# A change to a kernel

A Trainium2 kernel in raw Bass. Each change is traced through the code before it is run; then its result is given, and at the end why.

## The inputs

From the reference program:

~~~python
kernel_name = 'mk_adj_preln_d1_adj_r2_1c3452'
~~~

The reference program's inputs, by name, type and shape:

~~~text
x: float32 [2048, 256]
adj: int32 [2048, 2048]
nodemask: int32 [2048]
L0_gnn_h_target: float32 [2048, 256]
L0_gnn_ln1_scale: float32 [256]
L0_gnn_ln1_bias: float32 [256]
L0_gnn_Wq: float32 [256, 256]
L0_gnn_bq: float32 [256]
L0_gnn_Wk: float32 [256, 256]
L0_gnn_bk: float32 [256]
L0_gnn_Wv: float32 [256, 256]
L0_gnn_bv: float32 [256]
L0_gnn_Wo: float32 [256, 256]
L0_gnn_bo: float32 [256]
L0_gnn_ln2_scale: float32 [256]
L0_gnn_ln2_bias: float32 [256]
L0_gnn_W1: float32 [256, 1024]
L0_gnn_W2: float32 [1024, 256]
~~~

## The kernel

This version passes the check below. Parts that the changes do not touch are left out, as marked.

~~~python
from contextlib import ExitStack
import concourse.bass as bass
from concourse import mybir
F32 = mybir.dt.float32
F32R = mybir.dt.float32r
BF16 = mybir.dt.bfloat16
I32 = mybir.dt.int32
U32 = mybir.dt.uint32
U16 = mybir.dt.uint16
ACT = mybir.ActivationFunctionType
ALU = mybir.AluOpType
AX_X = mybir.AxisListType.X
P = 128
HEADS = 8
HD = 32
EPS = 1e-5
MASKED = -(2.0 ** 100)
HALF_EDGE = 8128.0
FLOOR = 1e-30
LIMIT = 2.0e17
CHUNK = 512
TILES = CHUNK // P
RING = 12
SLOTS = 3
RSQRT_GUESS = 0x5F3759DF
NEWTON = 3
WARM = 2
HALF = 2
def graph_attention(nc, x, adj, nodemask, h_target, ln1_scale, ln1_bias, Wq, bq, Wk, bk, Wv, bv, Wo, bo,
                    ln2_scale, ln2_bias, W1, W2, out):
    S, D = x.shape
    FF = W1.shape[1]
    NCH = S // CHUNK
    ST = S // P
    DC = D // P
    FC = FF // P
    GROUPS = D // P
    PER = P // HD
    PAIRS = PER // 2
    GT = GROUPS * ST
    NT = NCH * GT
    QSCALE = float(HD) ** -0.5
    LAST = NCH - 1
    ADDED = [0, 1, 3, 5, 7, 9, 11, 13]
    TAKEN = [i for i in range(ST) if i not in ADDED]
    OPS = (len(ADDED) - 1) * PAIRS
    def place(k):
        return k // GT, k % GT // ST, k % ST
    def added_through(k, pair):
        c, g, i = place(k)
        return (c * GROUPS + g) * OPS + max(ADDED.index(i) - 1, 0) * PAIRS + pair + 1
# ... lines 52 to 55 left out
    sums_saved = nc.dram_tensor("sums_saved", [HEADS, S], F32).ap()
    inverse_saved = nc.dram_tensor("inverse_saved", [HEADS, S], F32).ap()
    k_hi_saved = nc.dram_tensor("k_hi_saved", [P, GROUPS, S], F32).ap()
    k_lo_saved = nc.dram_tensor("k_lo_saved", [P, GROUPS, S], F32).ap()
    q_hi_saved = nc.dram_tensor("q_hi_saved", [P, GROUPS, S], F32).ap()
    q_lo_saved = nc.dram_tensor("q_lo_saved", [P, GROUPS, S], F32).ap()
    v_saved = nc.dram_tensor("v_saved", [P, ST, D], F32).ap()
    ht_saved = nc.dram_tensor("ht_saved", [P, ST, D], F32).ap()
    PACK = CHUNK * HEADS // P
    with ExitStack() as ctx:
        def sb(name, shape, dt, scope=ctx):
            return scope.enter_context(nc.sbuf_tensor(name, shape, dt))
        def sem(name):
            return ctx.enter_context(nc.semaphore(name))
        slot = [ctx.enter_context(nc.psum_tensor(f"slot{i}", [P, 2, CHUNK], F32)) for i in range(SLOTS)]
        acc = ctx.enter_context(nc.psum_tensor("acc", [P, 2, CHUNK], F32))
        slot4 = [s[:].rearrange("p a (b c) -> p (a b) c", c=D) for s in slot]
        acc4 = acc[:].rearrange("p a (b c) -> p (a b) c", c=D)
        VECTORS = (ln1_scale, ln1_bias, bk, bq, ln2_scale, ln2_bias, bv)
        NV = DC * len(VECTORS) + ST
# ... lines 76 to 81 left out
        nodes = sb("nodes", [P, ST], F32)
        qbias = sb("qbias", [P, GROUPS], F32)
        warm = sb("warm", [P, 1], F32)
        stats = sb("stats", [P, TILES, 6], F32)
        moments = sb("moments", [P, ST, 2], F32)
        second = sb("second", [P, TILES, 2], F32)
        second_t = sb("second_t", [P, TILES, 2], F32)
        shift = sb("shift", [P, ST, 1], F32)
        spread = sb("spread", [P, ST, 1], F32)
        newton = sb("newton", [P, TILES, 1], F32)
        rstd = sb("rstd", [P, ST, 1], F32)
        shift_t = sb("shift_t", [P, ST, 1], F32)
        spread_t = sb("spread_t", [P, ST, 1], F32)
        rstd_t = sb("rstd_t", [P, ST, 1], F32)
        largest = sb("largest", [P, 2], F32)
        largest_all = sb("largest_all", [P, 1], F32)
        largest_one = sb("largest_one", [1, 1], F32)
        flag = sb("flag", [1, 1], I32)
        row_index = sb("row_index", [P, ST], U32)
        sums = sb("sums", [P, NCH, PACK], F32)
        inverses = sb("inverses", [P, NCH, PACK], F32)
        wo = sb("wo", [P, DC, D], F32)
        gamma1_row = sb("gamma1_row", [P, D], F32)
        rest_row = sb("rest_row", [P, D], F32)
        inverse = sb("inverse", [P, GROUPS, CHUNK], F32)
        htn = sb("htn", [P, ST, D], F32)
        with ExitStack() as late:
            w1_lo = sb("w1_lo", [P, DC, FF], F32R, late)
            w2_lo = sb("w2_lo", [P, FC, D], F32R, late)
        maskT = sb("maskT", [P, 2, ST, CHUNK], BF16)
        att = ctx.enter_context(ExitStack())
        with ExitStack() as late:
            g_hi = sb("g_hi", [P, FC, CHUNK], F32R, late)
            g_lo = sb("g_lo", [P, FC, CHUNK], F32R, late)
            xr = sb("xr", [P, TILES, D], F32, late)
            out_T = sb("out_T", [P, DC, CHUNK], F32, late)
            g_full = sb("g_full", [P, 2, CHUNK], F32, late)
            result = sb("result", [P, TILES, D], F32, late)
        k_hi = sb("k_hi", [P, GROUPS, S], F32R, att)
        k_lo = sb("k_lo", [P, GROUPS, S], F32R, att)
        V = sb("V", [P, ST, D], F32, att)
        with ExitStack() as late:
            w1_hi = sb("w1_hi", [P, DC, FF], F32R, late)
            w2_hi = sb("w2_hi", [P, FC, D], F32R, late)
        q_hi, q_lo = [None, None], [None, None]
        q_hi[0] = sb("q_hi0", [P, GROUPS, CHUNK], F32R, att)
        q_lo[0] = sb("q_lo0", [P, GROUPS, CHUNK], F32R, att)
        adj_raw = sb("adj_raw", [P, 2, S], BF16, att)
        q_hi[1] = sb("q_hi1", [P, GROUPS, CHUNK], F32R, att)
        q_lo[1] = sb("q_lo1", [P, GROUPS, CHUNK], F32R, att)
        with ExitStack() as early:
            xs = sb("xs", [P, ST, D], F32, early)
            masked_beta = sb("masked_beta", [P, DC, S], F32, early)
            hsT = [sb(f"hsT{i}", [P, DC, CHUNK], F32, early) for i in range(2)]
            wk = sb("wk", [P, DC, D], F32, early)
            wv = sb("wv", [P, DC, D], F32, early)
            wq = sb("wq", [P, DC, D], F32, early)
            node_row = sb("node_row", [P, S], BF16, early)
        with ExitStack() as slow:
            logits = sb("logits", [P, 2, S // 2], F32, slow)
            turned = sb("turned", [P, ST, P], F32, slow)
            slow_q_hi = sb("slow_q_hi", [P, GROUPS, P], F32R, slow)
            slow_q_lo = sb("slow_q_lo", [P, GROUPS, P], F32R, slow)
            slow_adj = sb("slow_adj", [P, 2, S // 2], BF16, slow)
            slow_max = sb("slow_max", [P, 2], F32, slow)
            slow_sum = sb("slow_sum", [P, 2], F32, slow)
            slow_context = sb("slow_context", [P, GROUPS, P], F32, slow)
            slow_w1 = sb("slow_w1", [P, DC, FF], F32, slow)
            slow_w2 = sb("slow_w2", [P, FC, D], F32, slow)
            slow_x = sb("slow_x", [P, D], F32, slow)
            slow_y = sb("slow_y", [P, D], F32, slow)
            slow_yT = sb("slow_yT", [P, DC, P], F32, slow)
            slow_hidden = sb("slow_hidden", [P, FC, P], F32, slow)
            slow_result = sb("slow_result", [P, D], F32, slow)
            slow_gamma = sb("slow_gamma", [P, D], F32, slow)
            slow_beta = sb("slow_beta", [P, D], F32, slow)
        with ExitStack() as first_group:
            q_hi_staged = [sb(f"q_hi_staged{i}", [P, GROUPS, CHUNK], F32R, first_group) for i in range(NCH - 2)]
            q_lo_staged = [sb(f"q_lo_staged{i}", [P, GROUPS, CHUNK], F32R, first_group) for i in range(NCH - 2)]
        context = sb("context", [P, GROUPS, S], F32, att)
        with ExitStack() as late:
            yT_hi = sb("yT_hi", [P, DC, CHUNK], F32R, late)
            yT_lo = sb("yT_lo", [P, DC, CHUNK], F32R, late)
            yT = [sb(f"yT{i}", [P, DC, CHUNK], F32, late) for i in range(2)]
        probs = sb("probs", [P, RING, 2, CHUNK], F32, att)
        added_up = sb("added_up", [P, PAIRS, 2, CHUNK], F32, att)
        sums_wide = sb("sums_wide", [P, CHUNK], F32, att)
        raw = maskT[:, (LAST - 1) % 2].rearrange("p i t -> p (i t)").bitcast(F32)
        w1_raw = raw[:, 0:DC * FF].rearrange("p (c n) -> p c n", c=DC)
        w2_raw = raw[:, DC * FF:DC * FF + FC * D].rearrange("p (f d) -> p f d", f=FC)
        first = maskT[:, 1].rearrange("p i t -> p (i t)").bitcast(F32)
        bv_wide = first[:, 0:DC * P].rearrange("p (c n) -> p c n", c=DC)
        bo_row = first[:, DC * P:DC * P + D]
        x_in = [sem(f"x_in{c}") for c in range(NCH)]
        x_in_half = [sem(f"x_in_half{h}") for h in range(HALF)]
        ht_in = [sem(f"ht_in{c}") for c in range(NCH)]
        wk_in = sem("wk_in")
        wv_in = sem("wv_in")
        wq_in = sem("wq_in")
        vectors_in = sem("vectors_in")
        nodes_in = sem("nodes_in")
        columns_turned = sem("columns_turned")
        columns_made = sem("columns_made")
        node_row_in = sem("node_row_in")
        made = sem("made")
        index_made = sem("index_made")
        beta_masked = sem("beta_masked")
        nodes_made = sem("nodes_made")
        row_tested = sem("row_tested")
        q_scaled = sem("q_scaled")
        norm_x = sem("norm_x")
        centred = sem("centred")
        rectified = sem("rectified")
        norm_h = sem("norm_h")
        rooted_h = sem("rooted_h")
        normed_h = sem("normed_h")
        norm_t = sem("norm_t")
        rooted_t = sem("rooted_t")
        normed_t = sem("normed_t")
# ... lines 201 to 253 left out
        widened = sem("widened")
        gelu_full = sem("gelu_full")
        gelu_hi = sem("gelu_hi")
        gelu_lo = sem("gelu_lo")
        narrowed = sem("narrowed")
        x_again = sem("x_again")
        joined = sem("joined")
        out_turned = sem("out_turned")
        warmed = sem("warmed")
        summed = sem("summed")
        stored = sem("stored")
        largest_turned = sem("largest_turned")
# ... lines 266 to 291 left out
        def rows_of(c):
            return slice(c * TILES, (c + 1) * TILES)
        def half_of(h):
            return slice(h * TILES // HALF, (h + 1) * TILES // HALF)
        def cols_of(c):
            return slice(c * CHUNK, (c + 1) * CHUNK)
        def queries_made(c):
            return (q_hi[c], q_lo[c]) if c < 2 else (q_hi_staged[c - 2], q_lo_staged[c - 2])
        PROJECTED = (acc, slot[1], slot[2], acc)
        def packed(saved, c):
            return saved[:, cols_of(c)].rearrange("h (a b) -> h a b", b=PACK)
        def row_vector(v):
            return v.rearrange("(o d) -> o d", o=1).to_broadcast([P, D])
        def load_flag(engine, name):
            engine.wait_ge(flag_made, 2)
            engine.sem_inc(gate[name], 1)
            return engine.value_load(flag[0:1, 0:1], min_val=0, max_val=1)
        ATTENDED = {0: (1, slot4[1]), 2: (2, slot4[0]), 1: (3, acc4), 3: (4, slot4[2])}
        SECOND_A = 2 * TILES + 2
        SECOND = SECOND_A + 6
        HALF_A = 2 * TILES // HALF + 2
        HALF_STEPS = HALF_A + 6
        def source_steps(c):
            return SECOND * (c - 1) + HALF * HALF_STEPS if c else 0
        TARGET_A = 2 * TILES + 1
        TARGET = TARGET_A + 5
        LN2 = 2 * TILES + 3 + 3 * NEWTON + TILES
        SLOW_MIX = 8 + 3 * NEWTON + 5
        SPLITS = 4
        SPLIT_EVERY = 5
        SPLIT_FROM = PAIRS * NT - 46
        UG = PAIRS * ST
        UC = PAIRS * GT
        @block.sync
        def _(sp):
            def turn_mask(c, t):
                n = c * TILES + t
                sp.wait_ge(adj_in[n % 2], 16 * (n // 2 + 1))
                if c == 1 and t == 0:
                    sp.wait_ge(rest_made, 2)
                if c >= 2 and t == 0:
                    sp.wait_ge(masked, UC * (c - 1))
                if n:
                    sp.wait_ge(mask_turned[(n - 1) % 2], 16 * ((n - 1) // 2 + 1))
                sp.dma_start_transpose(maskT[:, c % 2, :, t * P:(t + 1) * P], adj_raw[:, n % 2, :]
                                       ).then_inc(mask_turned[n % 2], 16)
            def store_sums(c, g):
                G = c * GROUPS + g
                sp.wait_ge(sums_out, G + 1)
                sp.dma_start(sums_saved[g * PER:(g + 1) * PER, cols_of(c)], sums_wide[0:P:HD, :]
                             ).then_inc(sums_stored, 16)
            def pack_sums(c):
                sp.wait_ge(sums_stored, 16 * GROUPS * (c + 1))
                sp.dma_start(sums[:, c, :], packed(sums_saved, c)).then_inc(sums_in, 16)
            def spread_inverse(c):
                sp.wait_ge(inverted, c + 1)
                sp.dma_start(packed(inverse_saved, c), inverses[:, c, :]).then_inc(inverses_stored, 16)
                sp.wait_ge(inverses_stored, 16 * (c + 1))
                if c:
                    sp.wait_ge(divided, GROUPS * c)
                for g in range(GROUPS):
                    heads = inverse_saved[g * PER:(g + 1) * PER, cols_of(c)]
                    sp.dma_start(inverse[:, g, :], heads[:, None, :].to_broadcast([PER, HD, CHUNK])
                                 ).then_inc(inverses_in, 16)
            def keep_queries(c):
                sp.wait_ge(q_lo_out, GROUPS * (c + 1))
                for saved, made_at in zip((q_hi_saved, q_lo_saved), queries_made(c)):
                    sp.dma_start(saved[:, :, cols_of(c)], made_at[:].bitcast(F32)).then_inc(q_kept, 16)
            def load_queries(c):
                sp.wait_ge(scored, GT * (c - 1))
                sp.wait_ge(q_kept, 32 * NCH)
                for saved, place_of in ((q_hi_saved, q_hi), (q_lo_saved, q_lo)):
                    sp.dma_start(place_of[c % 2][:].bitcast(F32), saved[:, :, cols_of(c)]).then_inc(q_again, 16)
# ... lines 365 to 414 left out
            spread_inverse(LAST)
            def store_last(ts, ds, results):
                sp.wait_ge(summed, TILES * LAST + results)
                sp.dma_start(out_rows[:, rows_of(LAST), ds][:, ts, :], result[:, ts, ds]).then_inc(stored, 16)
            for c in range(LAST):
                for half in range(2):
                    ts = slice(half * TILES // 2, (half + 1) * TILES // 2)
                    sp.wait_ge(summed, TILES * c + (half + 1) * TILES // 2)
                    sp.dma_start(out_rows[:, rows_of(c), :][:, ts, :], result[:, ts, :]).then_inc(stored, 16)
                if c == LAST - 1:
# ... lines 425 to 432 left out
            with sp.If(general):
# ... lines 434 to 441 left out
                with sp.Fori(0, ST) as j:
# ... lines 443 to 446 left out
                    for dst, src in ((slow_q_hi, q_hi_saved), (slow_q_lo, q_lo_saved)):
                        sp.dma_start(dst[:].bitcast(F32), src[:, :, bass.ds(j * P, P)]).then_inc(slow_q_in, 16)
                    sp.dma_start(slow_x[:], x_rows[:, bass.ds(j, 1), :].rearrange("p o d -> p (o d)")
                                 ).then_inc(slow_x_in, 16)
                    sp.dma_start(slow_y[:], ht_saved[:, bass.ds(j, 1), :].rearrange("p o d -> p (o d)")
                                 ).then_inc(slow_x_in, 16)
                    sp.wait_ge(slow_summed, j + 2)
                    sp.sem_inc(gate["sp"], 1)
                    sp.dma_start(out_rows[:, bass.ds(j, 1), :].rearrange("p o d -> p (o d)"), slow_result[:]
                                 ).then_inc(slow_stored, 16)
                sp.wait_ge(slow_stored, 16 * (ST + 1))
        @block.gpsimd
        def _(pool):
            def load_adj(c, t):
                n = c * TILES + t
                if n >= 2:
                    pool.wait_ge(mask_turned[n % 2], 16 * (n // 2))
                pool.dma_start(adj_raw[:, n % 2, :], adj_rows[n]).then_inc(adj_in[n % 2], 16)
# ... lines 465 to 470 left out
            pool.dma_start(node_row[:], nodemask.rearrange("(o s) -> o s", o=1).to_broadcast([P, S])
                           ).then_inc(node_row_in, 16)
            nc.gpsimd.iota(row_index[:], pattern=[[P, ST]], base=0, channel_multiplier=1).then_inc(index_made, 1)
            pool.wait_ge(x_in[2], 16)
            load_adj(0, 0)
# ... lines 476 to 481 left out
            def add_up(c, g, i, pair):
                k = (c * GROUPS + g) * ST + i
                def at(tile):
                    return probs[:, ((k - i + tile) * PAIRS + pair) % RING]
                pool.wait_ge(exped, k * PAIRS + pair + 1)
                if i == ADDED[1]:
                    if k >= ST:
                        pool.wait_ge(closed, c * GROUPS + g)
                    nc.gpsimd.tensor_tensor(added_up[:, pair], at(ADDED[0]), at(i), ALU.add).then_inc(added, 1)
                else:
                    pool.wait_ge(added, added_through(k, pair) - PAIRS)
                    nc.gpsimd.tensor_tensor(added_up[:, pair], added_up[:, pair], at(i), ALU.add).then_inc(added, 1)
            def divide(c, g):
                pool.wait_ge(inverses_in, 16 * GROUPS * (c + 1))
                pool.wait_ge(context_out, GROUPS * c + g + 1)
                cc = context[:, g, cols_of(c)]
                nc.gpsimd.tensor_tensor(cc, cc, inverse[:, g, :], ALU.mult).then_inc(divided, 1)
            wide = [P, TILES, D]
            def make_residual(c, step):
                h = htn[:, rows_of(c), :]
                if step == 0:
                    if c == 0:
                        pool.wait_ge(rest_made, 2)
                        pool.wait_ge(ht_kept, 16)
                    nc.gpsimd.tensor_tensor(h, h, gamma1_row[:, None, :].to_broadcast(wide), ALU.mult
                                            ).then_inc(residual, 1)
                else:
                    pool.wait_ge(residual, 2 * c + 1)
                    nc.gpsimd.tensor_tensor(h, h, rest_row[:, None, :].to_broadcast(wide), ALU.add
                                            ).then_inc(residual, 1)
            for c in range(NCH):
                for g in range(GROUPS):
                    for i in ADDED[1:]:
                        for pair in range(PAIRS):
                            add_up(c, g, i, pair)
                        n = c + 1 + g
                        if i in (ADDED[4], ADDED[6]) and n < NCH and (c or g):
                            load_adj(n, 2 - 2 * g + (i == ADDED[6]))
                        elif i in (ADDED[4], ADDED[6]) and c == 0 and g == 0:
                            load_adj(1, 2 + (i == ADDED[6]))
                    if c and c < LAST:
                        divide(c - 1, g)
                    if c < LAST:
                        make_residual(c, g)
                    elif g == 0:
                        divide(c - 1, 0)
                        divide(c - 1, 1)
                        pool.wait_ge(w1_hi_made, SPLITS)
                        nc.gpsimd.tensor_tensor(w1_lo[:], w1_raw, w1_hi[:].bitcast(F32), ALU.subtract
                                                ).then_inc(w1_lo_made, 1)
            pool.wait_ge(y_lo_out, DC)
            make_residual(LAST, 0)
            make_residual(LAST, 1)
            pool.wait_ge(index_made, 1)
            pool.wait_ge(used, NT)
            pool.wait_ge(kept, 16 * 3)
            for c in range(NCH):
                if c:
                    pool.wait_ge(summed, TILES * c)
                for t in range(TILES):
                    n = c * TILES + t
                    pool.indirect_dma_start(
                        out=xr[:, t, :], out_offset=None, in_=x,
                        in_offset=bass.IndirectOffsetOnAxis(ap=row_index[:, n:n + 1], axis=0)).then_inc(x_again, 16)
            general = load_flag(pool, "pool")
            with pool.If(general):
                pool.wait_ge(slow_loaded, 16 * 7)
                with pool.Fori(0, ST) as j:
                    pool.wait_ge(slow_masked, j * (PAIRS * HEADS) + 1)
                    pool.sem_inc(gate["pool"], 1)
                    pool.dma_start(slow_adj[:].rearrange("p a s -> p (a s)"),
                                   adj_rows[bass.ds(j, 1)].rearrange("o p s -> (o p) s")).then_inc(slow_adj_in, 16)
        @block.scalar
        def _(act):
            for n, v in enumerate(VECTORS):
                act.dma_start(vec_rows[DC * n:DC * n + DC, :], v.rearrange("(g p) -> g p", p=P)
                              ).then_inc(vectors_in, 16)
            def rectify(ts):
                for t in ts:
                    nc.scalar.activation(xs[:, t, :], xs[:, t, :], ACT.Relu, bias=shift[:, t, :]
                                         ).then_inc(rectified, 1)
            def rectify_half(h):
                act.wait_ge(centred, h + 1)
                rectify(range(h * TILES // HALF, (h + 1) * TILES // HALF))
            def rectify_chunk(c):
                act.wait_ge(centred, HALF + c)
                rectify(range(c * TILES, (c + 1) * TILES))
            def root_of(ts):
                nc.scalar.activation(rstd[:, ts, :], spread[:, ts, :], ACT.Sqrt).then_inc(rooted_h, 1)
            def root_half(h):
                act.wait_ge(norm_h, HALF_A * (h + 1))
                root_of(half_of(h))
            def source_root(c):
                act.wait_ge(norm_h, source_steps(c) + SECOND_A)
                root_of(rows_of(c))
            def target_root(c):
                act.wait_ge(norm_t, TARGET * c + TARGET_A)
                nc.scalar.activation(rstd_t[:, rows_of(c), :], spread_t[:, rows_of(c), :], ACT.Sqrt
                                     ).then_inc(rooted_t, 1)
            def normalise(ts):
                for t in ts:
                    nc.scalar.activation(xs[:, t, :], xs[:, t, :], ACT.Identity, bias=shift[:, t, :],
                                         scale=rstd[:, t, :]).then_inc(normed_h, 1)
            def normalise_half(h):
                act.wait_ge(norm_h, HALF * HALF_A + 6 * (h + 1))
                normalise(range(h * TILES // HALF, (h + 1) * TILES // HALF))
            def normalise_source(c):
                act.wait_ge(norm_h, source_steps(c + 1))
                normalise(range(c * TILES, (c + 1) * TILES))
            def normalise_target(c):
                act.wait_ge(norm_t, TARGET * (c + 1))
                for t in range(c * TILES, (c + 1) * TILES):
                    nc.scalar.activation(htn[:, t, :], htn[:, t, :], ACT.Identity, bias=shift_t[:, t, :],
                                         scale=rstd_t[:, t, :]).then_inc(normed_t, 1)
            def keys_hi(c, groups=range(GROUPS)):
                for g in groups:
                    act.wait_ge(k_projected, GROUPS * c + g + 1)
                    nc.scalar.activation(k_hi[:, g, cols_of(c)], slot[1][:, g, :], ACT.Identity,
                                         bias=kbias[:, g:g + 1]).then_inc(k_hi_out, 1)
            def values_out(c):
                act.wait_ge(v_projected, c + 1)
                nc.scalar.copy(V[:, rows_of(c), :], slot4[2]).then_inc(v_out, 1)
            def target_affine(c):
                act.wait_ge(t_turned, c + 1)
                if c < 2:
                    act.wait_ge(v_projected, c + 3)
                else:
                    act.wait_ge(q_projected, GROUPS * (c - 1))
                for d in range(DC):
                    nc.scalar.activation(hsT[c % 2][:, d, :], (acc if c == 0 else slot[0])[:, d, :], ACT.Identity,
                                         bias=beta1[:, d:d + 1], scale=gamma1[:, d:d + 1]).then_inc(t_affine, 1)
            def queries_hi(c, groups=range(GROUPS)):
                for g in groups:
                    act.wait_ge(q_projected, GROUPS * c + g + 1)
                    nc.scalar.activation(queries_made(c)[0][:, g, :], PROJECTED[c][:, g, :],
                                         ACT.Identity, bias=qbias[:, g:g + 1]).then_inc(q_hi_out, 1)
            def mask_beta(c):
                if c == 0:
                    act.wait_ge(columns_made, 1)
                    act.wait_ge(row_tested, 1)
                for d in range(DC):
                    nc.scalar.activation(masked_beta[:, d, cols_of(c)], node_row[:, cols_of(c)], ACT.Identity,
                                         scale=beta1[:, d:d + 1]).then_inc(beta_masked, 1)
# ... lines 625 to 678 left out
            def exponentials(u):
                act.wait_ge(masked, u + 1)
                p = probs[:, u % RING]
                nc.scalar.activation(p, p, ACT.Exp).then_inc(exped, 1)
            def evacuate_context(G):
                c, g = G // GROUPS, G % GROUPS
                act.wait_ge(context_done, G + 1)
                if G == 0:
                    act.wait_ge(q_kept, 32 * NCH)
                nc.scalar.copy(context[:, g, cols_of(c)], acc[:, 0, :]).then_inc(context_out, 1)
            def evacuate_sums(G):
                act.wait_ge(closed, G + 1)
                if G:
                    act.wait_ge(sums_stored, 16 * G)
                nc.scalar.activation(sums_wide[:], acc[:, 1, :], ACT.Copy, bias=FLOOR).then_inc(sums_out, 1)
# ... lines 694 to 718 left out
            def y_affine(c):
                act.wait_ge(y_turned, c + 1)
                if c == 0:
                    act.wait_ge(w1_lo_made, 1)
                    act.wait_ge(kept, 16 * 3)
                if c >= 2:
                    act.wait_ge(joined, DC * (c - 1))
                for d in range(DC):
                    for dst in (yT_hi, yT[c % 2]):
                        nc.scalar.activation(dst[:, d, :], slot[2][:, d, :], ACT.Identity, bias=beta2_col[:, d:d + 1],
                                             scale=gamma2_col[:, d:d + 1]).then_inc(y_out, 1)
            def gelu(c):
                if c:
                    act.wait_ge(narrowed, DC * c)
                for f in range(FC):
                    n = c * FC + f
                    act.wait_ge(widened, n + 1)
                    if n >= 2:
                        act.wait_ge(gelu_lo, n - 1)
                    h = slot[f % 2][:, f // 2 % 2, :]
                    nc.scalar.activation(g_full[:, f % 2, :], h, ACT.Gelu_apprx_tanh).then_inc(gelu_full, 1)
                    nc.scalar.activation(g_hi[:, f, :], h, ACT.Gelu_apprx_tanh).then_inc(gelu_hi, 1)
# ... lines 741 to 773 left out
        def _(dve):
            def row_stats(src, t0, into, into0, signal, done, tiles=TILES):
                for t in range(tiles):
                    nc.vector.bn_stats(stats[:, t, :], src[:, t0 + t, :]).then_inc(signal, 1)
                dve.wait_ge(signal, done + tiles)
                for t in range(tiles):
                    nc.vector.bn_aggr(into[:, into0 + t, :], stats[:, t, :]).then_inc(signal, 1)
                dve.wait_ge(signal, done + 2 * tiles)
            def inverse_root(w, r, signal, done, tiles=TILES):
                step = newton[:, 0:tiles, :]
                nc.vector.reciprocal(r, r).then_inc(signal, 1)
                dve.wait_ge(signal, done + 1)
                nc.vector.tensor_tensor(step, r, r, ALU.mult).then_inc(signal, 1)
                dve.wait_ge(signal, done + 2)
                nc.vector.scalar_tensor_tensor(out=step, in0=w, scalar=-0.5, in1=step, op0=ALU.mult,
                                               op1=ALU.mult).then_inc(signal, 1)
                dve.wait_ge(signal, done + 3)
                nc.vector.scalar_tensor_tensor(out=r, in0=step, scalar=1.5, in1=r, op0=ALU.add, op1=ALU.mult
                                               ).then_inc(signal, 1)
                dve.wait_ge(signal, done + 4)
            def centre_rows(ts, done, tiles):
                row_stats(xs, ts.start, moments, ts.start, norm_x, done, tiles)
                nc.vector.tensor_scalar(shift[:, ts, :], moments[:, ts, 0:1], -1.0, None, ALU.mult
                                        ).then_inc(centred, 1)
            def centre_half(h):
                dve.wait_ge(x_in_half[h], 16)
                centre_rows(half_of(h), 2 * TILES // HALF * h, TILES // HALF)
            def centre(c):
                dve.wait_ge(x_in[c], 16)
                centre_rows(rows_of(c), 2 * TILES * c, TILES)
            def variances(ts, into0, base, tiles):
                dve.wait_ge(rectified, ts.stop)
                row_stats(xs, ts.start, second, into0, norm_h, base, tiles)
                nc.vector.tensor_scalar(spread[:, ts, :], moments[:, ts, 1:2], EPS, EPS * EPS, ALU.mult, ALU.add
                                        ).then_inc(norm_h, 1)
                dve.wait_ge(norm_h, base + 2 * tiles + 1)
                nc.vector.tensor_tensor(spread[:, ts, :], spread[:, ts, :], second[:, into0:into0 + tiles, 1:2], ALU.add
                                        ).then_inc(norm_h, 1)
            def scale_rows(ts, into0, base, tiles):
                inverse_root(spread[:, ts, :], rstd[:, ts, :], norm_h, base, tiles)
                nc.vector.tensor_tensor(rstd[:, ts, :], rstd[:, ts, :], nodes[:, ts][:, :, None], ALU.mult
                                        ).then_inc(norm_h, 1)
                dve.wait_ge(norm_h, base + 5)
                nc.vector.scalar_tensor_tensor(out=shift[:, ts, :], in0=second[:, into0:into0 + tiles, 0:1], scalar=-1.0,
                                               in1=rstd[:, ts, :], op0=ALU.mult, op1=ALU.mult).then_inc(norm_h, 1)
            def half_stats(h):
                variances(half_of(h), h * TILES // HALF, HALF_A * h, TILES // HALF)
            def half_scale(h):
                dve.wait_ge(rooted_h, h + 1)
                scale_rows(half_of(h), h * TILES // HALF, HALF * HALF_A + 6 * h, TILES // HALF)
            def source_stats(c):
                variances(rows_of(c), 0, source_steps(c), TILES)
            def source_scale(c):
                dve.wait_ge(rooted_h, HALF + c)
                scale_rows(rows_of(c), 0, source_steps(c) + SECOND_A, TILES)
            def target_stats(c):
                ts, base = rows_of(c), TARGET * c
                dve.wait_ge(ht_in[c], 16)
                row_stats(htn, c * TILES, second_t, 0, norm_t, base)
                nc.vector.tensor_scalar(spread_t[:, ts, :], second_t[:, :, 1:2], EPS, None, ALU.add
                                        ).then_inc(norm_t, 1)
            def target_scale(c):
                ts, base = rows_of(c), TARGET * c + TARGET_A
                dve.wait_ge(rooted_t, c + 1)
                inverse_root(spread_t[:, ts, :], rstd_t[:, ts, :], norm_t, base)
                nc.vector.scalar_tensor_tensor(out=shift_t[:, ts, :], in0=second_t[:, :, 0:1], scalar=-1.0,
                                               in1=rstd_t[:, ts, :], op0=ALU.mult, op1=ALU.mult).then_inc(norm_t, 1)
            def test_nodes():
                dve.wait_ge(node_row_in, 16)
                nc.vector.tensor_scalar(node_row[:], node_row[:], 1.0, None, ALU.is_equal).then_inc(row_tested, 1)
            def source_affine(c):
                dve.wait_ge(x_turned, c + 1)
                dve.wait_ge(beta_masked, DC * (c + 1))
                if c >= 2:
                    dve.wait_ge(v_projected, c - 1)
                for d in range(DC):
                    nc.vector.scalar_tensor_tensor(out=hsT[c % 2][:, d, :], in0=slot[0][:, d, :],
                                                   scalar=gamma1[:, d:d + 1], in1=masked_beta[:, d, cols_of(c)],
                                                   op0=ALU.mult, op1=ALU.add).then_inc(x_affine, 1)
            def keys_lo(c):
                for g in range(GROUPS):
                    dve.wait_ge(k_hi_out, GROUPS * c + g + 1)
                    nc.vector.scalar_tensor_tensor(out=k_lo[:, g, cols_of(c)], in0=slot[1][:, g, :],
                                                   scalar=kbias[:, g:g + 1], in1=k_hi[:, g, cols_of(c)].bitcast(F32),
                                                   op0=ALU.add, op1=ALU.subtract).then_inc(k_lo_out, 1)
            def queries_lo(c, groups=range(GROUPS)):
                hi, lo = queries_made(c)
                for g in groups:
                    dve.wait_ge(q_hi_out, GROUPS * c + g + 1)
                    nc.vector.scalar_tensor_tensor(out=lo[:, g, :], in0=PROJECTED[c][:, g, :],
                                                   scalar=qbias[:, g:g + 1], in1=hi[:, g, :].bitcast(F32),
                                                   op0=ALU.add, op1=ALU.subtract).then_inc(q_lo_out, 1)
            def add_rest():
                dve.wait_ge(rows_in, 16 * 3)
                nc.vector.tensor_tensor(rest_row[:], rest_row[:], bo_row, ALU.add).then_inc(rest_made, 1)
                dve.wait_ge(rest_made, 1)
                dve.wait_ge(rest_projected, 1)
                nc.vector.tensor_tensor(rest_row[:], rest_row[:], acc[:, 1, 0:D], ALU.add).then_inc(rest_made, 1)
# ... lines 872 to 877 left out
            dve.wait_ge(columns_made, 1)
            nc.vector.tensor_scalar(nodes[:], columns[:, NV - ST:NV], 1.0, None, ALU.is_equal).then_inc(nodes_made, 1)
            dve.wait_ge(nodes_made, 1)
            half_scale(0)
# ... lines 882 to 913 left out
            def invert(c):
                dve.wait_ge(sums_in, 16 * (c + 1))
                nc.vector.reciprocal(inverses[:, c, :], sums[:, c, :]).then_inc(inverted, 1)
# ... lines 917 to 937 left out
            def add_residual(c):
                n, src = ATTENDED[c]
                dve.wait_ge(attended, n)
                dve.wait_ge(residual, 2 * c + 2)
                y = htn[:, rows_of(c), :]
                nc.vector.tensor_tensor(y, src, y, ALU.add).then_inc(mixed, 1)
            va, ne, rs = spread[:, 0:TILES, :], newton[:], rstd[:, 0:TILES, :]
            def y_stats(c):
                dve.wait_ge(mixed, ATTENDED[c][0])
                row_stats(htn, c * TILES, second, 0, norm_y, c * LN2)
            def y_root(c):
                done = c * LN2 + 2 * TILES
                nc.vector.tensor_scalar(va, second[:, :, 1:2], EPS, None, ALU.add).then_inc(norm_y, 1)
                dve.wait_ge(norm_y, done + 1)
                nc.vector.tensor_scalar(rs.bitcast(I32), va.bitcast(I32), 1, None, ALU.arith_shift_right
                                        ).then_inc(norm_y, 1)
                dve.wait_ge(norm_y, done + 2)
                nc.vector.tensor_scalar(rs.bitcast(I32), rs.bitcast(I32), -1, RSQRT_GUESS, ALU.mult, ALU.add
                                        ).then_inc(norm_y, 1)
                dve.wait_ge(norm_y, done + 3)
                for k in range(NEWTON):
                    nc.vector.tensor_tensor(ne, rs, rs, ALU.mult).then_inc(norm_y, 1)
                    dve.wait_ge(norm_y, done + 4 + 3 * k)
                    nc.vector.scalar_tensor_tensor(out=ne, in0=va, scalar=-0.5, in1=ne, op0=ALU.mult, op1=ALU.mult
                                                   ).then_inc(norm_y, 1)
                    dve.wait_ge(norm_y, done + 5 + 3 * k)
                    nc.vector.scalar_tensor_tensor(out=rs, in0=ne, scalar=1.5, in1=rs, op0=ALU.add, op1=ALU.mult
                                                   ).then_inc(norm_y, 1)
                    dve.wait_ge(norm_y, done + 6 + 3 * k)
            def y_apply(c):
                for t in range(TILES):
                    y = htn[:, c * TILES + t, :]
                    nc.vector.tensor_scalar(y, y, second[:, t, 0:1], rs[:, t, :], ALU.subtract, ALU.mult
                                            ).then_inc(norm_y, 1)
            def turned_y_lo(c):
                for d in range(DC):
                    dve.wait_ge(y_out, 2 * (DC * c + d + 1))
                    nc.vector.tensor_tensor(yT_lo[:, d, :], yT[c % 2][:, d, :], yT_hi[:, d, :].bitcast(F32),
                                            ALU.subtract).then_inc(y_lo_out, 1)
            def split_gelu(c, f):
                dve.wait_ge(gelu_hi, c * FC + f + 1)
                nc.vector.tensor_tensor(g_lo[:, f, :], g_full[:, f % 2, :], g_hi[:, f, :].bitcast(F32),
                                        ALU.subtract).then_inc(gelu_lo, 1)
            def join(c):
                if c:
                    dve.wait_ge(out_turned, 2 * c)
                for d in range(DC):
                    dve.wait_ge(narrowed, DC * c + d + 1)
                    nc.vector.tensor_tensor(out_T[:, d, :], acc[:, d, :], yT[c % 2][:, d, :], ALU.add
                                            ).then_inc(joined, 1)
            def finish(c):
                dve.wait_ge(x_again, 16 * TILES * (c + 1))
                if c:
                    dve.wait_ge(stored, 32 * c)
                for t in range(TILES):
                    n = c * TILES + t
                    dve.wait_ge(out_turned, 2 * c + t // 2 + 1)
                    nc.vector.scalar_tensor_tensor(out=result[:, t, :], in0=acc4[:, t, :], scalar=nodes[:, n:n + 1],
                                                   in1=xr[:, t, :], op0=ALU.mult, op1=ALU.add).then_inc(summed, 1)
            def finish_last():
                def join_part(d, at, width):
                    ts = slice(at, at + width)
                    nc.vector.tensor_tensor(out_T[:, d, ts], acc[:, d, ts], yT[LAST % 2][:, d, ts], ALU.add
                                            ).then_inc(joined, 1)
                def result_part(t, d):
                    n, ds = LAST * TILES + t, slice(d * P, (d + 1) * P)
                    nc.vector.scalar_tensor_tensor(out=result[:, t, ds], in0=slot4[0][:, t, ds], scalar=nodes[:, n:n + 1],
                                                   in1=xr[:, t, ds], op0=ALU.mult, op1=ALU.add).then_inc(summed, 1)
                dve.wait_ge(out_turned, 2 * LAST)
                dve.wait_ge(narrowed, DC * LAST + 1)
                join_part(0, 0, CHUNK)
                dve.wait_ge(x_again, 16 * TILES * NCH)
                dve.wait_ge(stored, 32 * LAST)
                dve.wait_ge(out_turned, 2 * LAST + 1)
                for t in range(TILES):
                    result_part(t, 0)
                dve.wait_ge(narrowed, DC * NCH)
                for half in range(2):
                    join_part(1, half * CHUNK // 2, CHUNK // 2)
                for half in range(2):
                    dve.wait_ge(out_turned, 2 * LAST + 2 + half)
                    for t in range(half * TILES // 2, (half + 1) * TILES // 2):
                        result_part(t, 1)
            def split_second_weight():
                dve.wait_ge(w2_hi_made, SPLITS)
                nc.vector.tensor_tensor(w2_lo[:], w2_raw, w2_hi[:].bitcast(F32), ALU.subtract).then_inc(w2_lo_made, 1)
            def divide_last():
                dve.wait_ge(inverses_in, 16 * GROUPS * NCH)
                dve.wait_ge(context_out, GROUPS * NCH)
                for g in range(GROUPS):
                    cc = context[:, g, cols_of(LAST)]
                    nc.vector.tensor_tensor(cc, cc, inverse[:, g, :], ALU.mult).then_inc(last_divided, 1)
            def find_largest():
                dve.wait_ge(inverted, NCH)
                for n, src in enumerate((sums, inverses)):
                    nc.vector.tensor_reduce(largest[:, n:n + 1], src[:].rearrange("p c n -> p (c n)"), AX_X, ALU.max
                                            ).then_inc(largest_made, 1)
                dve.wait_ge(largest_made, 2)
                nc.vector.tensor_reduce(largest_all[:], largest[:], AX_X, ALU.max).then_inc(largest_made, 1)
            def make_flag():
                dve.wait_ge(largest_turned, 1)
                nc.vector.tensor_reduce(largest_one[:], slot[2][0:1, 0, 0:P], AX_X, ALU.max).then_inc(flag_made, 1)
                dve.wait_ge(flag_made, 1)
                nc.vector.tensor_scalar(flag[:], largest_one[:], LIMIT, None, ALU.is_gt).then_inc(flag_made, 1)
            add_residual(0)
            y_stats(0)
# ... lines 1044 to 1079 left out
            with dve.If(general):
# ... lines 1081 to 1083 left out
                with dve.Fori(0, ST) as j:
                    dve.wait_ge(slow_adj_in, j * 16 + 16)
                    dve.sem_inc(gate["dve"], 1)
                    nc.vector.tensor_scalar(slow_adj[:], slow_adj[:], 0.0, None, ALU.is_equal
                                            ).then_inc(slow_tested, 1)
                    dve.wait_ge(slow_tested, j + 1)
                    row = logits[:].rearrange("p a s -> p (a s)")
                    for h in range(HEADS):
# ... lines 1092 to 1100 left out
                        dve.wait_ge(slow_maxed, j * (2 * HEADS) + 2 * h + 1)
                        nc.vector.tensor_scalar(slow_max[:, 1:2], slow_max[:, 0:1], -1.0, None, ALU.mult
                                                ).then_inc(slow_maxed, 1)
                        dve.wait_ge(slow_exped, n + 1)
# ... lines 1105 to 1107 left out
                        dve.wait_ge(slow_scaled, j * (3 * HEADS) + 3 * h + 2)
                        nc.vector.tensor_scalar(logits[:], logits[:], slow_sum[:, 1:2], None, ALU.mult
                                                ).then_inc(slow_scaled, 1)
                    dve.wait_ge(slow_x_in, j * 32 + 32)
# ... lines 1112 to 1125 left out
                    dve.wait_ge(slow_mixed, base + 5)
                    nc.vector.tensor_scalar(sv, second[:, 0, 1:2], EPS, None, ALU.add).then_inc(slow_mixed, 1)
                    dve.wait_ge(slow_mixed, base + 6)
                    nc.vector.tensor_scalar(sr.bitcast(I32), sv.bitcast(I32), 1, None, ALU.arith_shift_right
                                           ).then_inc(slow_mixed, 1)
                    dve.wait_ge(slow_mixed, base + 7)
# ... lines 1132 to 1149 left out
                    dve.wait_ge(slow_mixed, base + 11 + 3 * NEWTON)
                    nc.vector.tensor_scalar(y, y, nodes[:, bass.ds(j, 1)], None, ALU.mult).then_inc(slow_mixed, 1)
                    dve.wait_ge(slow_mixed, base + 12 + 3 * NEWTON)
                    dve.wait_ge(slow_stored, j * 16 + 16)
# ... lines 1154 to 1159 left out
        def _(pe):
            def turn(dst, src, t0, signal, ready):
                for t in range(TILES):
                    pe.wait_ge(ready, t0 + t + 1)
                    for d in range(DC):
                        mm = pe.transpose(dst[:, d, t * P:(t + 1) * P], src[:, t0 + t, d * P:(d + 1) * P], ident[:])
                mm.then_inc(signal, 1)
            def turn_source(c):
                if c:
                    pe.wait_ge(x_affine, DC * c)
                turn(slot[0], xs, c * TILES, x_turned, normed_h)
            def turn_target(c):
                if c == 0:
                    pe.wait_ge(rest_made, 2)
                elif c == 1:
                    pe.wait_ge(x_affine, DC * NCH)
                else:
                    pe.wait_ge(t_affine, DC * c)
                turn(acc if c == 0 else slot[0], htn, c * TILES, t_turned, normed_t)
            def project(dst, w, hT, signal, ready, c, groups=range(GROUPS)):
                for g in groups:
                    for d in range(DC):
                        if g == 0:
                            pe.wait_ge(ready, DC * c + d + 1)
                        mm = pe.matmul(dst[:, g, :], w[:, d, g * P:(g + 1) * P], hT[:, d, :],
                                       start=(d == 0), stop=(d == DC - 1))
                    mm.then_inc(signal, 1)
            def keys(c):
                if c == 0:
                    pe.wait_ge(wk_in, 16)
                else:
                    pe.wait_ge(k_lo_out, GROUPS * c)
                project(slot[1], wk, hsT[c % 2], k_projected, x_affine, c)
# ... lines 1193 to 1205 left out
            def queries(c, groups=range(GROUPS)):
                if c == 0:
                    pe.wait_ge(q_scaled, 2)
                elif c == 1:
                    pe.wait_ge(k_lo_out, GROUPS * NCH)
                elif c == 2:
                    pe.wait_ge(v_out, NCH)
                else:
                    pe.wait_ge(q_lo_out, GROUPS)
                project(PROJECTED[c], wq, hsT[c % 2], q_projected, t_affine, c, groups)
            def project_rest():
                pe.wait_ge(wo_in, 16)
                pe.wait_ge(bv_spread, DC)
                for d in range(DC):
                    mm = pe.matmul(acc[:, 1, 0:D], bv_wide[:, d, :], wo[:, d, :], start=(d == 0), stop=(d == DC - 1))
                mm.then_inc(rest_projected, 1)
# ... lines 1222 to 1225 left out
            def warm_up(products):
                for n in range(products):
                    pe.matmul(acc[:, 1, :], ident[:], ident[:, None, :].to_broadcast([P, TILES, P]), start=True, stop=True)
            warm_up(WARM)
            turn_source(0)
# ... lines 1231 to 1275 left out
            def weigh(k):
                c, g, i = place(k)
                G = c * GROUPS + g
# ... lines 1279 to 1292 left out
            def sum_weights(k, half):
                c, g, i = place(k)
                G = c * GROUPS + g
# ... lines 1296 to 1305 left out
            def close(G):
                pe.wait_ge(added, OPS * (G + 1))
                for j in range(PER):
                    mm = pe.matmul(acc[HD * j:HD * j + HD, 1, :], ones[:], added_up[:, j // 2, j % 2, :],
                                   start=False, stop=True)
                mm.then_inc(closed, 1)
# ... lines 1312 to 1353 left out
            def turn_y(c):
                pe.wait_ge(norm_y, LN2 * (c + 1))
                if c:
                    pe.wait_ge(y_out, 2 * DC * c)
                if c == 2:
                    pe.wait_ge(mixed, ATTENDED[LAST][0])
                for t in range(TILES):
                    for d in range(DC):
                        mm = pe.transpose(slot[2][:, d, t * P:(t + 1) * P], htn[:, c * TILES + t, d * P:(d + 1) * P],
                                          ident[:])
                mm.then_inc(y_turned, 1)
# ... lines 1365 to 1381 left out
            def narrow_last():
                pe.wait_ge(summed, TILES * LAST)
                for d in range(DC):
                    for f in range(FC):
                        pe.wait_ge(gelu_lo, LAST * FC + f + 1)
                        ds, dst = slice(d * P, (d + 1) * P), acc[:, d, :]
                        pe.matmul(dst, w2_hi[:, f, ds], g_hi[:, f, :], start=(f == 0), stop=False)
                        pe.matmul(dst, w2_hi[:, f, ds], g_lo[:, f, :], start=False, stop=False)
                        mm = pe.matmul(dst, w2_lo[:, f, ds], g_hi[:, f, :], start=False, stop=(f == FC - 1))
                        if d == 1 and f == FC // 2:
                            pe.wait_ge(joined, DC * LAST + 1)
# ... lines 1393 to 1401 left out
            def narrow(c):
# ... lines 1403 to 1405 left out
                else:
                    pe.wait_ge(summed, TILES * c)
                for f in range(FC):
                    pe.wait_ge(gelu_lo, c * FC + f + 1)
                    for d in range(DC):
                        ds, dst = slice(d * P, (d + 1) * P), acc[:, d, :]
                        pe.matmul(dst, w2_hi[:, f, ds], g_hi[:, f, :], start=(f == 0), stop=False)
                        pe.matmul(dst, w2_hi[:, f, ds], g_lo[:, f, :], start=False, stop=False)
                        mm = pe.matmul(dst, w2_lo[:, f, ds], g_hi[:, f, :], start=False, stop=(f == FC - 1))
                        if f == FC - 1:
                            mm.then_inc(narrowed, 1)
            def turn_out(c):
                pe.wait_ge(joined, DC * (c + 1))
                for t in range(TILES):
                    for d in range(DC):
                        mm = pe.transpose(acc4[:, t, d * P:(d + 1) * P], out_T[:, d, t * P:(t + 1) * P], ident[:])
                    if t % 2:
                        mm.then_inc(out_turned, 1)
# ... lines 1424 to 1491 left out
_INS = ['x', 'adj', 'nodemask', 'L0_gnn_h_target', 'L0_gnn_ln1_scale', 'L0_gnn_ln1_bias', 'L0_gnn_Wq', 'L0_gnn_bq',
        'L0_gnn_Wk', 'L0_gnn_bk', 'L0_gnn_Wv', 'L0_gnn_bv', 'L0_gnn_Wo', 'L0_gnn_bo', 'L0_gnn_ln2_scale',
        'L0_gnn_ln2_bias', 'L0_gnn_W1', 'L0_gnn_W2']
def kernel(**inputs):
# ... lines 1496 to 1501 left out
    for name in _INS:
        a = _np.ascontiguousarray(inputs[name])
        arrays[f"in_{name}"] = a
        args.append(nc.dram_tensor(f"in_{name}", a.shape, _mybir.dt.from_np(a.dtype), kind="ExternalInput").ap())
    shape = inputs['x'].shape
    args.append(nc.dram_tensor("out_0", shape, _mybir.dt.float32, kind="ExternalOutput").ap())
# ... lines 1508 to 1511 left out
~~~

## The check

Each version is built for the chip and then run in the instruction-level simulator with its race detector on. The run must end, and the outputs must be finite and agree with the reference within bounds. A version can fail by a data race, a semaphore race, a deadlock, NaN or inf, wrong values, a read of memory that it has not written, or a refusal by the build. The simulator fills memory that was never written with NaN and refuses most reads of bytes that still belong to an earlier tile.

## Change 1, to the kernel above

~~~diff
--- before.py
+++ after.py
@@ -113,7 +113,6 @@
         with ExitStack() as late:
             g_hi = sb("g_hi", [P, FC, CHUNK], F32R, late)
             g_lo = sb("g_lo", [P, FC, CHUNK], F32R, late)
-            xr = sb("xr", [P, TILES, D], F32, late)
             out_T = sb("out_T", [P, DC, CHUNK], F32, late)
             g_full = sb("g_full", [P, 2, CHUNK], F32, late)
             result = sb("result", [P, TILES, D], F32, late)
@@ -163,6 +162,7 @@
             yT_hi = sb("yT_hi", [P, DC, CHUNK], F32R, late)
             yT_lo = sb("yT_lo", [P, DC, CHUNK], F32R, late)
             yT = [sb(f"yT{i}", [P, DC, CHUNK], F32, late) for i in range(2)]
+            xr = sb("xr", [P, ST, D], F32, late)
         probs = sb("probs", [P, RING, 2, CHUNK], F32, att)
         added_up = sb("added_up", [P, PAIRS, 2, CHUNK], F32, att)
         sums_wide = sb("sums_wide", [P, CHUNK], F32, att)
@@ -535,14 +535,10 @@
             pool.wait_ge(index_made, 1)
             pool.wait_ge(used, NT)
             pool.wait_ge(kept, 16 * 3)
-            for c in range(NCH):
-                if c:
-                    pool.wait_ge(summed, TILES * c)
-                for t in range(TILES):
-                    n = c * TILES + t
-                    pool.indirect_dma_start(
-                        out=xr[:, t, :], out_offset=None, in_=x,
-                        in_offset=bass.IndirectOffsetOnAxis(ap=row_index[:, n:n + 1], axis=0)).then_inc(x_again, 16)
+            for n in range(ST):
+                pool.indirect_dma_start(
+                    out=xr[:, n, :], out_offset=None, in_=x,
+                    in_offset=bass.IndirectOffsetOnAxis(ap=row_index[:, n:n + 1], axis=0)).then_inc(x_again, 16)
             general = load_flag(pool, "pool")
             with pool.If(general):
                 pool.wait_ge(slow_loaded, 16 * 7)
@@ -986,14 +982,15 @@
                     nc.vector.tensor_tensor(out_T[:, d, :], acc[:, d, :], yT[c % 2][:, d, :], ALU.add
                                             ).then_inc(joined, 1)
             def finish(c):
-                dve.wait_ge(x_again, 16 * TILES * (c + 1))
+                if c == 0:
+                    dve.wait_ge(x_again, 16 * ST)
                 if c:
                     dve.wait_ge(stored, 32 * c)
                 for t in range(TILES):
                     n = c * TILES + t
                     dve.wait_ge(out_turned, 2 * c + t // 2 + 1)
                     nc.vector.scalar_tensor_tensor(out=result[:, t, :], in0=acc4[:, t, :], scalar=nodes[:, n:n + 1],
-                                                   in1=xr[:, t, :], op0=ALU.mult, op1=ALU.add).then_inc(summed, 1)
+                                                   in1=xr[:, n, :], op0=ALU.mult, op1=ALU.add).then_inc(summed, 1)
             def finish_last():
                 def join_part(d, at, width):
                     ts = slice(at, at + width)
@@ -1002,11 +999,10 @@
                 def result_part(t, d):
                     n, ds = LAST * TILES + t, slice(d * P, (d + 1) * P)
                     nc.vector.scalar_tensor_tensor(out=result[:, t, ds], in0=slot4[0][:, t, ds], scalar=nodes[:, n:n + 1],
-                                                   in1=xr[:, t, ds], op0=ALU.mult, op1=ALU.add).then_inc(summed, 1)
+                                                   in1=xr[:, n, ds], op0=ALU.mult, op1=ALU.add).then_inc(summed, 1)
                 dve.wait_ge(out_turned, 2 * LAST)
                 dve.wait_ge(narrowed, DC * LAST + 1)
                 join_part(0, 0, CHUNK)
-                dve.wait_ge(x_again, 16 * TILES * NCH)
                 dve.wait_ge(stored, 32 * LAST)
                 dve.wait_ge(out_turned, 2 * LAST + 1)
                 for t in range(TILES):
~~~

### Trace

1. The hunks in order.
 a. `xr` leaves the `late` scope that holds `g_hi, g_lo, out_T, g_full, result`. The last three move down by the old size of `xr`.
 b. `xr` returns with shape `[P, ST, D]` behind `yT`, in the `late` scope that closes before `probs`.
 c. Pool: one loop over `n` issues 16 gathers into `xr[:, n, :]`. The `summed` waits are gone.
 d. `finish`: the `x_again` wait occurs only at c == 0, for `16 * ST`. The read becomes `xr[:, n, :]`.
 e. `result_part` reads `xr[:, n, ds]`.
 f. `finish_last` loses its `x_again` wait.

2. Sizes. Eight heads of 32 give D = 256, so DC = GROUPS = 2, PER = 4 and PAIRS = 2. `ADDED` reaching 13 and the four keys of `ATTENDED` fit ST = 16, S = 2048, NCH = 4. Then GT = 32, NT = 128, and the last unit is u = 255. `w1_raw` and `w2_raw` need 4·FF floats within the 4096 floats of half of `maskT`, so FF is at most 1024.

3. Hunk a: do the shifted buffers land on a different owner? From the start of `k_hi`, the owners are `k_hi` 0–16384, `k_lo` 16384–32768 and `V` 32768–49152.
 With FC = 8, `g_hi` and `g_lo` fill the first two. The old `xr, out_T, g_full, result` filled `V` exactly, at 4096 bytes each. Now `out_T` is at V+0, `g_full` at V+4096 and `result` at V+8192. With FC = 4 all three stay inside `k_lo`. No new owner appears in either case.
 The writers are `gelu` (Act), and `join`, `finish` and `finish_last` (DVE). `y_affine(0)` contains `act.wait_ge(kept, 16 * 3)`, which covers the saving DMAs. `gelu(0)` needs `widened`, whose PE work needs `yT_hi`. `join` needs `narrowed`, which needs `gelu_lo`, and `finish` needs `out_turned`. Each writer is therefore behind `kept` and behind the attention matmuls on PE, whatever its offset within `V`. This closes.

4. Hunk b: what does the new `xr` overlay? `context` takes `GROUPS * S * 4` = 16384 bytes. Counted from its end, `yT_hi` is 0–4096, `yT_lo` 4096–8192, `yT` 8192–16384 and `xr` 16384–32768. `probs` starts at the same base with 12 slots of 4096 bytes, 49152 in all. `xr` is thus ring slots 4 to 7. It does not reach `added_up` or `sums_wide`, and the peak does not grow, since 32768 is less than 49152.

5. Question: which accesses of slots 4 to 7 come last, and are the gathers behind them? The last units in those slots are u = 244, 245, 246, 247 (244 % 12 = 4). They belong to k = 122 and 123. Units 252–255 use slots 0–3, so slots 4–7 retire earlier than the slots that `yT_hi` and `yT` already overwrite.

6. Pool's own reads: a gather issued after an add in the queue is not thereby ordered after its completion, so a wait is needed. In the last group (base k = 112), tile 11 is k = 123, units 246 and 247, slots 6 and 7. Tile 13 is k = 125, slots 10 and 11, outside `xr`.
 Before the add of tile 13, Pool runs `pool.wait_ge(added, added_through(k, pair) - PAIRS)`. For k = 125 and pair 0 that is 98 + 12 + 0 + 1 − 2 = 109; for pair 1 it is 110. Increment 109 is tile 11 pair 0 and increment 110 is tile 11 pair 1. Both reads of slots 6 and 7 have completed before the last add issues, and so before any gather. Closed by that wait.

7. PE's reads: `pool.wait_ge(used, NT)` precedes the gathers. The `weigh` and `sum_weights` bodies are partly left out, so which matmul carries `used` cannot be seen.
 There is a second path. `pool.wait_ge(y_lo_out, DC)` stands earlier on Pool. `y_lo_out` = 2 needs `y_out`, which needs `y_turned` from PE. `y_affine(0)` writes `yT_hi` over slot 0, whose last tenant is u = 252, k = 126. The unchanged overlay therefore requires `turn_y(0)`, or another wait of Act before `y_affine(0)`, to follow the PE work on k = 126. The Trainium skill's tensor engine page states that matmuls start and complete in program order, so the reads of k = 122 and 123 are over by then. This relies partly on the placement of unseen calls, but both paths agree.

8. Writes of slots 4–7 by masks, and the in-place `ACT.Exp`, precede those PE reads through `masked` and `exped`. Any weighing of k = 123 needs its exponential done. This closes with step 7.

9. After the gathers, does anything write 16384–32768 again? `yT` of both parities ends at 16384. `divide_last` touches `context`, below the base. `added_up` and `sums_wide` lie above `probs`. The slow buffers start where `context` starts and do cover `xr`: `slow_w2` begins near 31760 from that start and `xr` at 32768.
 `slow_w1` and `slow_w2` are loaded on a path whose lines are left out. The visible SP order has `sp.If(general)` behind the stores that wait for `summed`, which counts completed reads of `xr`; Pool's `slow_adj` load is behind `slow_loaded`. The part of the last store near line 425 is unseen. On ordinary inputs `general` should be 0.

10. Hunk c: the 16 gathers add 16 each to `x_again`, 256 in total as before. The removed `summed` waits protected the reuse of `xr[:, t, :]` by a later chunk. Each n now has its own rows: n = 0 to row 0, n = 7 to row 7, n = 15 to row 15. Nothing is reused, so nothing needs that protection.
 Several DMAs share one semaphore. The skill's DMA page warns that a partial count can be met by a later DMA's early completions. The only wait is for `16 * ST` = 256, the full total, which no subset can meet. No semaphore race arises.
 Each gather names 128 rows, so 16 in flight are about 2048 row moves, some 128 per engine and side. That is small against a 16 KiB per partition carveout.

11. Hunks d and f: DVE reads chunks 1 to 3 without an `x_again` wait of their own. The `finish` call lines are left out, but `out_turned` thresholds and `stored` at `32 * c` put c = 0 first and `finish_last` at the end. DVE has then already waited for 256, which means all bytes of all 16 rows. The index n = c·4 + t gives 0, 7 and 11 for first, middle and late trips; `result_part` gives 12 to 15. These match the rows and columns gathered, so the values are right and every byte is written first.

12. Deadlock question: `finish(0)` now needs every gather. Pool's waits before them are `y_lo_out` 2, `residual` 7 (its own), `index_made`, `used` 128 and `kept` 48. None depends on `summed`, `stored` or `finish(0)`; `y_lo_out` comes from `turned_y_lo(0)`, needed before `out_turned` can exist. The cycle risk falls, since Pool no longer waits for `summed`.
 Pool reaches `load_flag` sooner, but it still waits for `flag_made` 2 and increments its gate by the same count. SP also keeps its waits on `summed`, and `result` reuse still has `stored`.

13. Operand rules: `xr[:, n, :]` is fp32 `[128, 256]` in SBUF, like the old slice. The other tensor input is PSUM, so only one input comes from PSUM.

14. No fault was found. The riskiest new access is the gather into slots 4–7 of `probs`. It is closed for Pool by the `added` wait of 109 and 110, and for PE by `used` 128 together with `y_lo_out`. The residual doubt is the unseen placement of calls and the slow path. The forecast is a pass.

Verdict before the run: it passes the check (chance of passing: 91 in 100).

### Result

The version passed the check. It also gave the right result on a Trainium2 chip.

## Why change 1 passed

A near version failed with a data race:

~~~text
RaceCondition: Single-core race (core 0)
WRITE(g_full) without proper synchronization with prior op READ(w1_hi) which is PE instruction #2769, but this WRITE is only synchronized with PE instructions through #2765.
Prior Instruction I-6773 :  PE Matmult out=[dt.float32@slot1_set:[[1024, 128], [1, 512]]] in=[dt.float32r@yT_hi_set+512:[[1024, 128], [1, 512]], dt.float32r@w1_hi_set+1152:[[2048, 128], [1, 128]]] start_tensor_calc=False stop_tensor_calc=False tile_size=(128, 128) tile_position=(0, 0) 
[cut]
~~~

From that version to this one:

~~~diff
--- before.py
+++ after.py
@@ -114,5 +114,4 @@
             g_hi = sb("g_hi", [P, FC, CHUNK], F32R, late)
             g_lo = sb("g_lo", [P, FC, CHUNK], F32R, late)
-            xr = sb("xr", [P, ST, D], F32, late)
             out_T = sb("out_T", [P, DC, CHUNK], F32, late)
             g_full = sb("g_full", [P, 2, CHUNK], F32, late)
@@ -164,4 +163,5 @@
             yT_lo = sb("yT_lo", [P, DC, CHUNK], F32R, late)
             yT = [sb(f"yT{i}", [P, DC, CHUNK], F32, late) for i in range(2)]
+            xr = sb("xr", [P, ST, D], F32, late)
         probs = sb("probs", [P, RING, 2, CHUNK], F32, att)
         added_up = sb("added_up", [P, PAIRS, 2, CHUNK], F32, att)
~~~

The easiest place to break is the layout. Growing `xr` to `[P, ST, D]` makes it 16384 bytes per partition, and the scope that holds `g_hi` has no room for it. `g_hi` and `g_lo` take 16384 bytes each, so they fill `k_hi` and `k_lo`.

In the near version `xr` fills `V` exactly. `out_T`, `g_full` and `result` then fall past 49152, where `w1_hi` (8192 bytes) and `w2_hi` begin. `g_full` covers bytes 4096 to 8191 of `w1_hi`.

The message reads `w1_hi_set+1152`, which is byte 4608: the d = 1, f = 1 weights going into slot 1. The write is likely the `g_full[:, f % 2, :]` of f = 0, since `act.wait_ge(widened, n + 1)` waits only for the first hidden block. Even ordered, it would spoil weights that later chunks need (not run).

Here `xr = sb("xr", [P, ST, D], F32, late)` stands after `yT`, on ring slots 4 to 7 of `probs`. `out_T`, `g_full` and `result` stay inside the dead `V`. Pool's last reads of those slots are held by the `added` waits for 109 and 110, and the other engines' by `used` and `y_lo_out`. The deciding rule, who owns the bytes, comes from the code; the message confirms it.

The trace in hindsight. The forecast was right. Step 3 decided it: it placed `g_full` at V+4096 and found no new owner, which is exactly what the near version loses. Steps 4 to 6 then cleared the new home of `xr`; 244 % 12 = 4 and 98 + 12 + 0 + 1 − 2 = 109 both recount. The message's `w1_hi` row of 2048 elements gives FF = 1024, so the FC = 8 branch of step 3 is the real one. Step 7 leaned on left-out `used` placement and on the old overlay being sound, step 11 on unseen `finish` calls; the run found no race or wrong value there. The slow path in step 9 stays open unless the inputs set `general`.

To carry over. When a buffer grows inside a scope that overlays others, recompute the offset of every buffer after it and name the owner of those bytes; then find the last reader of the bytes the grown buffer itself now covers.
